# A change to a kernel

A Trainium2 kernel in Tile for eight cores. Each change is traced through the code before it is run; then its result is given, and at the end why.

## The reference

~~~python
import numpy as np
import jax
import jax.numpy as jnp
def _softmax(x, axis=-1):
    return jax.nn.softmax(x, axis=axis)
def _gelu(x):
    return jax.nn.gelu(x, approximate=True)
def _silu(x):
    return jax.nn.silu(x)
def _sigmoid(x):
    return jax.nn.sigmoid(x)
def _layernorm(x, axis=-1, eps=1e-05):
    m = jnp.mean(x, axis=axis, keepdims=True)
    v = jnp.var(x, axis=axis, keepdims=True)
    return (x - m) / jnp.sqrt(v + eps)
def _scatter_add(tgt, idx, src, axis=0):
    return tgt.at[idx].add(src)
def _segment_sum(src, seg, n):
    return jax.ops.segment_sum(src, seg, n)
kernel_name = 'mk_prb_d1_jaxref_r8_4e994b'
def setup_float32(seed: int=0):
    np.random.seed(seed)
    _w = jnp.asarray
    def _L0_attn_setup():
        import jax, jax.numpy as jnp
        import numpy as np
        DIM = 128
        HEADS = 16
        HEAD_DIM = DIM // HEADS
        def get_rope_matrix(seq_len: int, dim: int) -> jnp.ndarray:
            half = dim // 2
            inv_freq = 1.0 / 10000.0 ** (jnp.arange(half, dtype=jnp.float32) / half)
            sinusoid = jnp.arange(seq_len, dtype=jnp.float32)[:, None] * inv_freq[None, :]
            return jnp.concatenate([jnp.cos(sinusoid), jnp.sin(sinusoid)], axis=-1)
        key = jax.random.key(0)
        ks = jax.random.split(key, 6)
        B, T, D = (2, 256, DIM)
        scale = 1.0 / np.sqrt(D)
        return {'x': jax.random.normal(ks[0], (B, T, D), dtype=jnp.float32), 'Wq': jax.random.normal(ks[1], (D, D), dtype=jnp.float32) * scale, 'Wk': jax.random.normal(ks[2], (D, D), dtype=jnp.float32) * scale, 'Wv': jax.random.normal(ks[3], (D, D), dtype=jnp.float32) * scale, 'Wo': jax.random.normal(ks[4], (D, D), dtype=jnp.float32) * scale, 'bo': jax.random.normal(ks[5], (D,), dtype=jnp.float32) * 0.01}
    _L0_attn_in = _L0_attn_setup()
    def _L0_ffn_setup():
        import jax, jax.numpy as jnp
        import numpy as np
        NUM_GEMMS = 8
        HIDDEN = 128
        INTER = 512
        key = jax.random.key(0)
        k_x, k_w1, k_b1, k_w2, k_b2 = jax.random.split(key, 5)
        x = jax.random.normal(k_x, (8, 256, HIDDEN), dtype=jnp.float32)
        s1 = 1.0 / np.sqrt(HIDDEN)
        s2 = 1.0 / np.sqrt(INTER)
        W1 = jax.random.uniform(k_w1, (NUM_GEMMS, INTER, HIDDEN), jnp.float32, -s1, s1)
        b1 = jax.random.uniform(k_b1, (NUM_GEMMS, INTER), jnp.float32, -s1, s1)
        W2 = jax.random.uniform(k_w2, (NUM_GEMMS, HIDDEN, INTER), jnp.float32, -s2, s2)
        b2 = jax.random.uniform(k_b2, (NUM_GEMMS, HIDDEN), jnp.float32, -s2, s2)
        return {'x': x, 'W1': W1, 'b1': b1, 'W2': W2, 'b2': b2}
    _L0_ffn_in = _L0_ffn_setup()
    _d = {'L0_attn_x': _L0_attn_in['x'], 'L0_attn_Wq': _L0_attn_in['Wq'], 'L0_attn_Wk': _L0_attn_in['Wk'], 'L0_attn_Wv': _L0_attn_in['Wv'], 'L0_attn_Wo': _L0_attn_in['Wo'], 'L0_attn_bo': _L0_attn_in['bo'], 'L0_ffn_W1': _L0_ffn_in['W1'], 'L0_ffn_b1': _L0_ffn_in['b1'], 'L0_ffn_W2': _L0_ffn_in['W2'], 'L0_ffn_b2': _L0_ffn_in['b2']}
    _x0 = _d['L0_attn_x']
    _d['L0_attn_x'] = jax.random.normal(jax.random.fold_in(jax.random.key(0), 1), (8, 512, 128), dtype=_x0.dtype)
    del _x0
    return _d
def reference_float32(L0_attn_x, L0_attn_Wq, L0_attn_Wk, L0_attn_Wv, L0_attn_Wo, L0_attn_bo, L0_ffn_W1, L0_ffn_b1, L0_ffn_W2, L0_ffn_b2):
    def _L0_attn_ref(x, Wq, Wk, Wv, Wo, bo):
        import jax, jax.numpy as jnp
        import numpy as np
        DIM = 128
        HEADS = 16
        HEAD_DIM = DIM // HEADS
        def get_rope_matrix(seq_len: int, dim: int) -> jnp.ndarray:
            half = dim // 2
            inv_freq = 1.0 / 10000.0 ** (jnp.arange(half, dtype=jnp.float32) / half)
            sinusoid = jnp.arange(seq_len, dtype=jnp.float32)[:, None] * inv_freq[None, :]
            return jnp.concatenate([jnp.cos(sinusoid), jnp.sin(sinusoid)], axis=-1)
        B, T, D = x.shape
        H, hd = (HEADS, HEAD_DIM)
        def split_heads(y):
            return y.reshape(B, T, H, hd).transpose(0, 2, 1, 3)
        q = split_heads(x @ Wq)
        k = split_heads(x @ Wk)
        v = split_heads(x @ Wv)
        rope = get_rope_matrix(T, hd)
        v_r = jnp.einsum('bhnd,sd->bhns', v, rope)
        scores = jax.nn.softmax(jnp.einsum('bhnd,bhmd->bhnm', q, k) / jnp.sqrt(jnp.float32(hd)), axis=-1)
        out = jnp.einsum('bhnm,bhms->bhns', scores, v_r)
        out = jnp.einsum('bhnt,ts->bhns', out, rope)
        out = out.transpose(0, 2, 1, 3).reshape(B, T, D)
        return out @ Wo + bo
    def _L0_ffn_ref(x, W1, b1, W2, b2):
        import jax, jax.numpy as jnp
        import numpy as np
        NUM_GEMMS = 8
        HIDDEN = 128
        INTER = 512
        orig_shape = x.shape
        token_num = int(np.prod(orig_shape[:-1]))
        m = token_num // NUM_GEMMS
        xg = x.reshape(NUM_GEMMS, m, HIDDEN)
        h1 = jnp.einsum('gmh,goh->gmo', xg, W1) + b1[:, None, :]
        h2 = jnp.einsum('gmo,gho->gmh', h1, W2) + b2[:, None, :]
        return h2.reshape(orig_shape)
    x = L0_attn_x
    xn = _layernorm(x, axis=-1)
    x = x + _L0_attn_ref(xn, L0_attn_Wq, L0_attn_Wk, L0_attn_Wv, L0_attn_Wo, L0_attn_bo) + _L0_ffn_ref(xn, L0_ffn_W1, L0_ffn_b1, L0_ffn_W2, L0_ffn_b2)
    return x
_drawn_inputs = setup_float32
def setup_float32(seed=0):
    import zlib
    import numpy as np
    out = dict(_drawn_inputs(seed))
    spreads = {}
    factors = {'L0_attn_bo': 64.0,
     'L0_ffn_W1': 5.414,
     'L0_ffn_b1': 8.0,
     'L0_ffn_W2': 5.129,
     'L0_ffn_b2': 64.0}
    for name, (base, spread) in spreads.items():
        noise = np.random.default_rng([zlib.crc32(name.encode()), seed]).standard_normal(out[name].shape)
        drawn = base * np.exp(spread * noise) if base else spread * noise
        out[name] = jnp.asarray(drawn.astype(out[name].dtype))
    for name, factor in factors.items():
        out[name] = (out[name] * factor).astype(out[name].dtype)
    return out
def setup_inputs():
    return {k: jnp.asarray(v).astype(jnp.bfloat16) for k, v in setup_float32(0).items()}
def reference(**inputs):
    out = reference_float32(**{k: v.astype(jnp.float32) for k, v in inputs.items()})
    return jax.tree.map(lambda v: v.astype(jnp.bfloat16), out)
~~~

## The kernel

This version passes the check below.

~~~python
import numpy as np
import concourse.bass as bass
import concourse.tile as tile
from concourse import mybir
from concourse.libnrt import ArmIdentity
from concourse.kernels.custom_comms.operand import get_peer_info
ALL = ("core_a", "core_b", "hbm")
T, D, H, HD, C = 512, 128, 16, 8, 4
EPS = 1e-5
BLOCKS = ((0, 0, 128), (2, 0, 64), (2, 64, 96), (2, 96, 128))
GROUP = list(range(8))
SAFE = 35.0
def input_shard_spec():
    return {
        "L0_attn_x": (ALL, None, None),
        "L0_ffn_W1": (ALL, None, None),
        "L0_ffn_b1": (ALL, None),
        "L0_ffn_W2": (ALL, None, None),
        "L0_ffn_b2": (ALL, None),
    }
def _rope_gram():
    import ml_dtypes
    half = HD // 2
    inv = (1.0 / 10000.0 ** (np.arange(half, dtype=np.float32) / half)).astype(np.float32)
    ang = np.arange(T, dtype=np.float32)[:, None] * inv[None, :]
    r = np.concatenate([np.cos(ang), np.sin(ang)], axis=-1).astype(np.float64)
    g = np.kron(np.eye(H), r.T @ r)
    hi = g.astype(ml_dtypes.bfloat16)
    lo = (g - hi.astype(np.float64)).astype(ml_dtypes.bfloat16)
    return np.concatenate([hi, lo], axis=1)
def _send_to_rank0(tc, cc, sem, every, y):
    pa_of = {ArmIdentity(k, n=128).logical: ArmIdentity(k, n=128).pa for k in range(128)}
    for arm in tc.SwitchCoreId([mybir.EngineType.Pool], n=128):
        rank = arm.logical % 8
        root = arm.logical - rank
        if rank:
            to = get_peer_info(arm.pa, pa_of[root])
            cc.remote_dma(
                every[:, rank - 1], y, remote_sem=sem, pid=to.peer_pid, routing_id=to.peer_routing_id,
                dma_engine_mask=to.peer_dma_mask,
            )
        else:
            cc.wait_entry_barrier(synchronizes=[every])
            inc = sum(bin(get_peer_info(pa_of[root + r], arm.pa).peer_dma_mask).count("1") for r in range(1, 8))
            cc.wait_inc(sem, inc, acquire=[every])
def kernel(tc, ins, outs):
    nc = tc.nc
    bf, f32 = mybir.dt.bfloat16, mybir.dt.float32
    ACT = mybir.ActivationFunctionType
    ALU = mybir.AluOpType
    ET = mybir.EngineType
    AX = mybir.AxisListType
    V = nc.vector
    x = ins["L0_attn_x"][0, :, :].rearrange("(p c) d -> p c d", c=C)
    out = outs[0]
    gram = nc.inline_tensor(_rope_gram(), name="rope_gram")
    scale = 1.0 / float(np.sqrt(np.float32(HD)))
    with tc.sbuf_pool(name="sb", bufs=1) as sb, tc.psum_pool(name="ps", bufs=3) as ps, tc.psum_pool(
        name="b0", bufs=1
    ) as pb0, tc.psum_pool(name="b1", bufs=1) as pb1:
        def keep(shape, name, dt=bf):
            return sb.tile(shape, dt, name=name)
        x_sb = keep([128, C, D], "x_sb")
        ident = keep([128, 128], "ident")
        cen = keep([128, 128], "cen")
        zero = keep([128, 128], "zero")
        wqkv = keep([128, 3, D], "wqkv")
        wc = keep([128, 2, D], "wc")
        gr = keep([128, 2, D], "gr")
        wo = keep([128, D], "wo")
        w1 = keep([128, 4, D], "w1")
        w2 = keep([128, 512], "w2")
        b1 = keep([128, 4], "b1")
        brow = keep([1, 2, D], "brow")
        every = [keep([128, 7, 2 * D], f"every{i}") for i in range(2)]
        vpad = keep([128, C, 4, 4, 4, HD], "vpad")
        onesp = keep([128, 4, 4, HD], "onesp")
        ones = keep([128, 128], "ones")
        mask = keep([128, 4], "mask", f32)
        heads = keep([128, 32], "heads")
        xT = keep([128, 256], "xT")
        rstdb = keep([128, 2], "rstdb")
        lnv = keep([128, 2], "lnv", f32)
        half = keep([128, 2], "half", f32)
        kraw = keep([128, 2, 256], "kraw", f32)
        epst = keep([128, 1], "epst", f32)
        xn = keep([128, C, D], "xn")
        st = keep([128, C, 6], "st", f32)
        mv = keep([128, C, 2], "mv", f32)
        rstd = keep([128, C], "rstd", f32)
        xnT = keep([128, T], "xnT")
        kT = keep([128, T], "kT")
        qT = keep([128, T], "qT")
        qm = keep([128, 4, T], "qm")
        wo2 = keep([128, D], "wo2")
        wf = keep([128, D], "wf")
        bias = keep([128, D], "bias")
        row0 = keep([128, 128], "row0")
        w2T = keep([128, 4, D], "w2T")
        base = keep([128, C, D], "base", f32)
        sq = keep([128, 2, T], "sq")
        top = keep([64, 1], "top")
        row = keep([1, 64], "row", f32)
        worst = keep([1, 1], "worst", f32)
        flag = keep([1, 1], "flag", mybir.dt.int32)
        nc.scalar.preload_act_table_set("natural_log_exp_and_others")
        nc.sync.dma_start(out=x_sb[:, 0:2], in_=x[:, 0:2])
        nc.sync.dma_start(out=wqkv[:, 0, :], in_=ins["L0_attn_Wk"][:, :])
        nc.sync.dma_start(out=wqkv[:, 1, :], in_=ins["L0_attn_Wq"][:, :])
        nc.sync.dma_start(out=x_sb[:, 2:4], in_=x[:, 2:4])
        nc.sync.dma_start(out=wqkv[:, 2, :], in_=ins["L0_attn_Wv"][:, :])
        nc.sync.dma_start(out=w2[:], in_=ins["L0_ffn_W2"][0, :, :])
        nc.sync.dma_start(out=w1[:], in_=ins["L0_ffn_W1"][0, :, :].rearrange("(c p) h -> p c h", p=128))
        nc.sync.dma_start(out=gr[:], in_=gram[:, :].rearrange("p (t d) -> p t d", t=2))
        nc.sync.dma_start(out=wo[:], in_=ins["L0_attn_Wo"][:, :])
        with nc.allow_non_contiguous_dma(reason="512 bias values, once"):
            nc.sync.dma_start(out=b1[:], in_=ins["L0_ffn_b1"][0, :].rearrange("(c p) -> p c", p=128))
        nc.sync.dma_start(out=brow[:, 0, :], in_=ins["L0_ffn_b2"][:, :])
        nc.sync.dma_start(out=brow[:, 1, :], in_=ins["L0_attn_bo"][:].rearrange("(o d) -> o d", o=1))
        with tc.manual_schedule(engines={ET.Pool}):
            nc.gpsimd.memset(ident[:], 0.0)
            nc.gpsimd.affine_select(
                out=ident[:], in_=ident[:], compare_op=ALU.not_equal, fill=1.0, base=0, pattern=[[-1, 128]],
                channel_multiplier=1,
            )
            for e in every:
                nc.gpsimd.memset(e[:], 0.0)
        with tc.collective(
            replica_groups=[GROUP], shared_outs=[e[:] for e in every], sems=len(BLOCKS)
        ) as cc, tc.manual_schedule(engines={ET.PE, ET.Activation, ET.DVE}):
            V.memset(zero[:], 0.0)
            V.memset(half[:], -0.5)
            V.memset(epst[:], EPS)
            V.memset(ones[:], 1.0)
            V.memset(onesp[:], 0.0)
            for s in range(4):
                V.memset(onesp[:, s, s, :], 1.0)
            V.memset(heads[:], 0.0)
            V.memset(bias[:], 0.0)
            V.memset(row0[:], 0.0)
            V.memset(row0[0:1, :], 1.0)
            V.memset(vpad[:, 0:2], 0.0)
            V.tensor_reduce(
                out=mask[:], in_=ident[:].rearrange("p (j s d) -> p s j d", j=4, s=4), axis=AX.XY, op=ALU.add
            )
            with nc.allow_low_precision("0 and 1"):
                V.tensor_reduce(out=heads[:, 0:H], in_=ident[:].rearrange("p (h d) -> p h d", h=H), axis=AX.X, op=ALU.add)
            V.tensor_scalar(out=cen[:], in0=ident[:], scalar1=-1.0 / D, scalar2=None, op0=ALU.add)
            warm = ps.tile([128, 2, 512], f32, tag="s", name="warm")
            def spin(k, n=128):
                for _ in range(k):
                    nc.tensor.matmul(warm[:, 0, 0:n], zero[:], zero[:, 0:n], start=True, stop=True)
            def hs(hf):
                return slice(hf * 256, hf * 256 + 256)
            def cs2(hf):
                return (2 * hf, 2 * hf + 1)
            def stats(hf):
                for c in cs2(hf):
                    V.bn_stats(out=st[:, c, :], in_=x_sb[:, c, :])
                for c in cs2(hf):
                    V.bn_aggr(out=mv[:, c, :], in_=st[:, c, :])
            def to_rstd(hf):
                c = slice(2 * hf, 2 * hf + 2)
                if hf == 0:
                    nc.scalar.activation(lnv[:], mv[:, c, 1], ACT.Ln, bias=epst[:])
                    nc.scalar.activation(rstd[:, c], lnv[:], ACT.Exp, scale=-0.5)
                else:
                    nc.gpsimd.tensor_scalar(out=rstd[:, c], in0=mv[:, c, 1], scalar1=EPS, scalar2=None, op0=ALU.add)
                    nc.gpsimd.tensor_tensor(out=rstd[:, c], in0=rstd[:, c], in1=half[:], op=ALU.pow)
            def norm(hf):
                for c in cs2(hf):
                    V.tensor_scalar(
                        out=xn[:, c, :], in0=x_sb[:, c, :], scalar1=mv[:, c, 0:1], scalar2=rstd[:, c : c + 1],
                        op0=ALU.subtract, op1=ALU.mult,
                    )
            def put_mask(hf, s):
                V.tensor_scalar(
                    out=qm[:, s, hs(hf)], in0=qT[:, hs(hf)], scalar1=mask[:, s : s + 1], scalar2=None, op0=ALU.mult
                )
            spin(17)
            xT_ps = pb0.tile([128, 256], bf, tag="b0", name="xT_ps")
            for c in range(2):
                nc.tensor.transpose(xT_ps[:, c * 128 : (c + 1) * 128], x_sb[:, c, :], ident[:])
            nc.scalar.copy(xT[:], xT_ps[:])
            stats(0)
            to_rstd(0)
            spin(1)
            for i, (pool, tag) in enumerate(((pb1, "b1"), (ps, "s"))):
                wc_ps = pool.tile([128, D], f32, tag=tag, name="wc_ps")
                nc.tensor.matmul(wc_ps[:], cen[:], wqkv[:, i, :], start=True, stop=True)
                V.tensor_copy(wc[:, i, :], wc_ps[:])
                spin(1)
            V.tensor_copy(rstdb[:], rstd[:, 0:2])
            raw = [pool.tile([128, 256], f32, tag=tag, name="raw_ps") for pool, tag in ((pb0, "b0"), (ps, "s"))]
            for i in range(2):
                nc.tensor.matmul(raw[i][:], wc[:, i, :], xT[:], start=True, stop=True)
                nc.scalar.copy(kraw[:, i, :], raw[i][:])
                spin(1)
            rb = pb1.tile([128, 256], f32, tag="b1", name="rb")
            for c in range(2):
                nc.tensor.matmul(
                    rb[:, c * 128 : (c + 1) * 128], rstdb[:, c : c + 1].broadcast_to([128, 128]), ident[:],
                    start=True, stop=True,
                )
            V.tensor_tensor(out=kT[:, 0:256], in0=kraw[:, 0, :], in1=rb[:], op=ALU.mult)
            V.scalar_tensor_tensor(
                out=qm[:, 0, 0:256], in0=kraw[:, 1, :], scalar=mask[:, 0:1], in1=rb[:], op0=ALU.mult, op1=ALU.mult
            )
            norm(0)
            V.tensor_tensor(out=qT[:, 0:256], in0=kraw[:, 1, :], in1=rb[:], op=ALU.mult)
            spin(6)
            def bank(shape, dt, name):
                return pb1.tile(shape, dt, tag="b1", name=name)
            def transp(t, hf):
                for i, c in enumerate(cs2(hf)):
                    nc.tensor.transpose(t[:, i * 128 : (i + 1) * 128], xn[:, c, :], ident[:])
            def projv(v_ps, hf):
                for i, c in enumerate(cs2(hf)):
                    nc.tensor.matmul(
                        v_ps[:, i].rearrange("p j s d -> p (j s d)"), xnT[:, c * 128 : (c + 1) * 128],
                        wqkv[:, 2, :], start=True, stop=True,
                    )
            def putv(v_ps, hf):
                for s in range(4):
                    V.tensor_copy(vpad[:, 2 * hf : 2 * hf + 2, :, s, s, :], v_ps[:, :, :, s, :])
            def step_x0():
                put_mask(0, 1)
                stats(1)
                to_rstd(1)
                t = bank([128, 256], bf, "xnT0_ps")
                transp(t, 0)
                V.tensor_copy(xnT[:, 0:256], t[:])
                put_mask(0, 2)
                put_mask(0, 3)
            def step_v0():
                v_ps = bank([128, 2, 4, 4, HD], f32, "v0_ps")
                projv(v_ps, 0)
                putv(v_ps, 0)
                norm(1)
                V.memset(vpad[:, 2:4], 0.0)
            def step_x1():
                t = bank([128, 768], bf, "xnT1_ps")
                transp(t, 1)
                for c in range(4):
                    nc.tensor.transpose(t[:, 256 + c * 128 : 384 + c * 128], w2[:, c * 128 : (c + 1) * 128], ident[:])
                V.tensor_copy(xnT[:, 256:512], t[:, 0:256])
                V.tensor_copy(w2T[:].rearrange("p c d -> p (c d)"), t[:, 256:768])
            def step_qk1():
                qk1 = bank([128, 2, 256], f32, "qk1")
                for i in range(2):
                    nc.tensor.matmul(qk1[:, i, :], wqkv[:, i, :], xnT[:, 256:512], start=True, stop=True)
                V.tensor_copy(kT[:, 256:512], qk1[:, 0, :])
                V.tensor_copy(qT[:, 256:512], qk1[:, 1, :])
            def step_v1():
                t = bank([128, 4, D], f32, "v1_ps")
                v_ps = t[:, 0:2].rearrange("p c (j s d) -> p c j s d", j=4, s=4)
                projv(v_ps, 1)
                nc.tensor.matmul(t[:, 2, :], gr[:, 0, :], wo[:], start=True, stop=False)
                nc.tensor.matmul(t[:, 2, :], gr[:, 1, :], wo[:], start=False, stop=True)
                for c in range(4):
                    nc.tensor.matmul(t[:, 3, :], w1[:, c, :], w2T[:, c, :], start=(c == 0), stop=(c == 3))
                putv(v_ps, 1)
                V.tensor_copy(wo2[:], t[:, 2, :])
                V.tensor_copy(wf[:], t[:, 3, :])
                for i, m in enumerate((kT, qT)):
                    V.tensor_tensor(out=sq[:, i, :], in0=m[:], in1=m[:], op=ALU.mult)
            def step_norms():
                n2 = bank([64, T], f32, "n2")
                for i in range(2):
                    nc.tensor.matmul(
                        n2[32 * i : 32 * i + 32, :], heads[:], sq[:, i, :], start=True, stop=True,
                        tile_position=(0, 32 * i), skip_group_check=True,
                    )
                with nc.allow_low_precision("a bound"):
                    V.tensor_reduce(out=top[:], in_=n2[:], axis=AX.X, op=ALU.max)
                for s in range(4):
                    put_mask(1, s)
            def step_flag():
                t = bank([1, 256], f32, "flag_ps")
                bT = t[:, 128:160].bitcast(bf)
                nc.tensor.transpose(bT, top[:], ident[0:64, 0:64])
                for c in range(4):
                    nc.tensor.matmul(t[:, 0:D], b1[:, c : c + 1], w2T[:, c, :], start=(c == 0), stop=False)
                for i in range(2):
                    nc.tensor.matmul(t[:, 0:D], ones[0:1, 0:1], brow[:, i, :], start=False, stop=(i == 1))
                V.tensor_copy(row[:], bT)
                V.tensor_copy(bias[0:1, :], t[:, 0:D])
                V.tensor_tensor(out=row[:, 0:32], in0=row[:, 0:32], in1=row[:, 32:64], op=ALU.mult)
                V.tensor_reduce(out=worst[:], in_=row[:, 0:32], axis=AX.X, op=ALU.max)
                V.tensor_scalar(
                    out=flag[:], in0=worst[:], scalar1=(SAFE / scale) ** 2, scalar2=None, op0=ALU.is_le
                )
            def step_ffn():
                f_ps = bank([128, C, D], f32, "f_ps")
                for c in range(C):
                    nc.tensor.matmul(f_ps[:, c, :], xnT[:, c * 128 : (c + 1) * 128], wf[:], start=True, stop=False)
                    nc.tensor.matmul(f_ps[:, c, :], row0[:], bias[:], start=False, stop=True)
                V.tensor_tensor(out=base[:], in0=f_ps[:], in1=x_sb[:], op=ALU.add)
            def safe_attention(tiles, pts):
                vn = keep([128, C, 128], "vn")
                hm = keep([128, H], "hm", f32)
                av = keep([128, T], "av", f32)
                avb = keep([128, T], "avb")
                V.tensor_copy(hm[:], heads[:, 0:H])
                for c in range(C):
                    for s in range(4):
                        V.tensor_copy(
                            vn[:, c].rearrange("p (j s d) -> p j s d", j=4, s=4)[:, :, s, :], vpad[:, c, :, s, s, :]
                        )
                V.memset(av[:], 0.0)
                with tc.For_i(0, H, 1) as h:
                    qh = keep([128, T], "qh")
                    V.tensor_scalar(out=qh[:], in0=qT[:], scalar1=hm[:, bass.ds(h, 1)], scalar2=None, op0=ALU.mult)
                    o = ps.tile([128, T], f32, tag="s", name="o_ps")
                    for c in range(C):
                        cols = slice(c * 128, (c + 1) * 128)
                        sp = pb1.tile([128, T], f32, tag="b1", name="row_ps")
                        nc.tensor.matmul(sp[:], qh[:, cols], kT[:], start=True, stop=True)
                        nmx = sb.tile([128, 1], f32, tag="nmx", bufs=2, name="nmx")
                        rs = sb.tile([128, 1], f32, tag="rs", bufs=2, name="rs")
                        pr = sb.tile([128, T], bf, tag="pr", bufs=2, name="pr")
                        V.tensor_reduce(out=nmx[:], in_=sp[:], axis=AX.X, op=ALU.max)
                        V.tensor_scalar(out=nmx[:], in0=nmx[:], scalar1=-scale, scalar2=None, op0=ALU.mult)
                        nc.scalar.activation(pr[:], sp[:], ACT.Exp, bias=nmx[:], scale=scale, accum_out=rs[:])
                        V.reciprocal(rs[:], rs[:])
                        V.tensor_scalar(out=pr[:], in0=pr[:], scalar1=rs[:], scalar2=None, op0=ALU.mult)
                        tp = pb1.tile([128, C, 128], bf, tag="b1", name="tp_ps")
                        prT = sb.tile([128, C, 128], bf, tag="prT", bufs=2, name="prT")
                        for m in range(C):
                            nc.tensor.transpose(tp[:, m, :], pr[:, m * 128 : (m + 1) * 128], ident[:])
                        V.tensor_copy(prT[:], tp[:])
                        for m in range(C):
                            nc.tensor.matmul(o[:, cols], vn[:, m, :], prT[:, m, :], start=(m == 0), stop=(m == C - 1))
                    V.scalar_tensor_tensor(
                        out=av[:], in0=o[:], scalar=hm[:, bass.ds(h, 1)], in1=av[:], op0=ALU.mult, op1=ALU.add
                    )
                V.tensor_copy(avb[:], av[:])
                yp = pb1.tile([128, C, D], f32, tag="b1", name="ysafe_ps")
                for c in range(C):
                    nc.tensor.matmul(yp[:, c, :], avb[:, c * 128 : (c + 1) * 128], wo2[:], start=True, stop=True)
                V.tensor_tensor(out=base[:], in0=yp[:], in1=base[:], op=ALU.add)
                V.memset(wo2[:], 0.0)
                V.memset(qm[:], 0.0)
                V.memset(accs[0][:, 0, :], 0.0)
                V.memset(accs[0][:, 1, :], 1.0)
                for t in tiles:
                    V.memset(t[:], 0.0)
                for pt in pts:
                    V.memset(pt[:], 1.0)
            def width(b):
                return 2 * (BLOCKS[b][2] - BLOCKS[b][1])
            groups = []
            for b in range(len(BLOCKS)):
                per = 512 // width(b)
                if per < C:
                    todo = [(s, c) for c0 in range(0, C, per) for s in range(4) for c in range(c0, c0 + per)]
                else:
                    k = per // C
                    todo = [(s, c) for s0 in range(0, 4, k) for c in range(C) for s in range(s0, s0 + k)]
                for i in range(0, len(todo), per):
                    groups.append((b, todo[i : i + per], i == 0, i + per == len(todo)))
            accs = {}
            def scores(g, spins):
                b, sc, _, _ = g
                bc, p0, p1 = BLOCKS[b]
                tiles = [ps.tile([128, 2, len(sc), width(b)], f32, tag="s", name="sps") for _ in range(2)]
                for _ in range(spins):
                    nc.tensor.matmul(
                        tiles[0][:, 0].rearrange("p i n -> p (i n)")[:, 0:128], zero[:], zero[:], start=True, stop=True,
                        skip_group_check=True,
                    )
                runs = [(i, s, c) for i, (s, c) in enumerate(sc) if i == 0 or c != sc[i - 1][1]]
                k = len(sc) // len(runs)
                for jp in range(2):
                    for i, s, c in runs:
                        for jj in range(2):
                            j = 2 * jp + jj
                            q = qm[32 * j : 32 * j + 32, s : s + k, bc * 128 : bc * 128 + 256]
                            nc.tensor.matmul(
                                tiles[jp][:, jj, i : i + k, :].rearrange("p s (c q) -> p s c q", c=2),
                                kT[32 * j : 32 * j + 32, c * 128 : (c + 1) * 128],
                                q.rearrange("p s (c q) -> p s c q", c=2)[:, :, :, p0:p1],
                                start=True, stop=True, tile_position=(32 * j, 0),
                            )
                return tiles
            def exps(g, tiles, cuts=(1, 1)):
                pts = []
                for t, cut in zip(tiles, cuts):
                    pt = sb.tile(list(t.shape), bf, tag="pt", bufs=6, name="pt")
                    w = t.shape[2] // cut
                    for i in range(0, t.shape[2], w):
                        nc.scalar.activation(pt[:, :, i : i + w], t[:, :, i : i + w], ACT.Exp, scale=scale)
                    pts.append(pt)
                return pts
            def pv(g, pts, by_pair=False):
                b, sc, first, last = g
                n = width(b)
                if b not in accs:
                    pool, tag = (pb0, "b0") if b % 2 == 0 else (pb1, "b1")
                    accs[b] = pool.tile([128, 2, n], f32, tag=tag, name="acc")
                acc = accs[b]
                for js in ((0, 1), (2, 3)) if by_pair else (range(4),):
                    for i, (s, c) in enumerate(sc):
                        for kind in range(2):
                            for j in js:
                                lhsT = vpad[:, c, j, s] if kind == 0 else onesp[:, s]
                                nc.tensor.matmul(
                                    acc[32 * j : 32 * j + 32, kind, :],
                                    lhsT.rearrange("p q d -> p (q d)"),
                                    pts[j // 2][:, j % 2, i, :],
                                    start=first and i == 0 and kind == 0,
                                    stop=last and i == len(sc) - 1,
                                    skip_group_check=True,
                                    tile_position=(0, 32 * j),
                                )
            def epilogue(b):
                bc, p0, p1 = BLOCKS[b]
                w = p1 - p0
                n = 2 * w
                acc = accs[b]
                rt = keep([128, n], f"rt{b}", f32)
                onT = keep([128, n], f"onT{b}")
                if b == len(BLOCKS) - 1:
                    lt = keep([128, n], "lt", f32)
                    nc.scalar.activation(lt[:], acc[:, 1, :], ACT.Ln)
                    nc.scalar.activation(rt[:], lt[:], ACT.Exp, scale=-1.0)
                else:
                    V.reciprocal(rt[:], acc[:, 1, :])
                V.tensor_tensor(out=onT[:], in0=acc[:, 0, :], in1=rt[:], op=ALU.mult)
                def rest():
                    yp = (pb0 if b % 2 == 0 else pb1).tile([128, 2, D], f32, tag=f"b{b % 2}", name="y_ps")
                    y = keep([128, 2, D], f"y{b}")
                    for c in range(2):
                        nc.tensor.matmul(
                            yp[p0:p1, c, :], onT[:, c * w : (c + 1) * w], wo2[:], start=True, stop=True,
                            skip_group_check=True, tile_position=(0, p0),
                        )
                    V.tensor_tensor(out=y[p0:p1], in0=yp[p0:p1], in1=base[p0:p1, bc : bc + 2, :], op=ALU.add)
                    yf = y[p0:p1].rearrange("p c d -> p (c d)")
                    box = every[min(b, 1)]
                    _send_to_rank0(tc, cc, cc.sems[b], box[p0:p1], yf)
                    dst = out[:, :, :].rearrange("r (p c) d -> p r (c d)", c=C)[p0:p1, :, bc * D : (bc + 2) * D]
                    nc.sync.dma_start(out=dst[:, 0, :], in_=yf)
                    nc.sync.dma_start(out=dst[:, 1:8, :], in_=box[p0:p1])
                return rest
            steps = [step_x0, step_v0, step_x1, step_qk1, step_v1, step_norms, step_flag, step_ffn]
            prev = None
            later = {}
            safe = None
            for gi, g in enumerate(groups):
                tiles = scores(g, (2, 8, 0, 0, 0, 0, 0, 0)[gi] if gi < 8 else 2)
                if gi == 8:
                    with tc.If(safe == 0):
                        safe_attention(tiles, prev[1])
                pts = exps(g, tiles, (1, 2) if gi == len(groups) - 1 else (1, 1))
                if gi == 7:
                    safe = nc.values_load(flag[0:1, 0:1], min_val=0, max_val=1)
                for f in later.pop(gi, []) + steps[gi : gi + 1]:
                    f()
                if prev is not None:
                    pv(*prev)
                    if prev[0][3]:
                        later.setdefault(gi + (2 if prev[0][0] < 2 else 1), []).append(epilogue(prev[0][0]))
                prev = (g, pts)
            pv(*prev, by_pair=True)
            epilogue(prev[0][0])()
~~~

## The check

Each version is built for the chip and then run in the instruction-level simulator with its race detector on. The run must end, and the outputs must be finite and agree with the reference within bounds. A version can fail by a data race, a semaphore race, a deadlock, NaN or inf, wrong values, a read of memory that it has not written, or a refusal by the build. The simulator fills memory that was never written with NaN and refuses most reads of bytes that still belong to an earlier tile. Tile gives a tile its slot at its first write; tiles of one tag take their slots in the order in which the code first writes them, while other ready work may be reordered; a deadlock over slots is found when the kernel is built.

## Change 1, to the kernel above

~~~diff
--- before.py
+++ after.py
@@ -7,7 +7,7 @@
 ALL = ("core_a", "core_b", "hbm")
 T, D, H, HD, C = 512, 128, 16, 8, 4
 EPS = 1e-5
-BLOCKS = ((0, 0, 128), (2, 0, 64), (2, 64, 96), (2, 96, 128))
+BLOCKS = ((0, 0, 128), (2, 0, 96), (2, 96, 128))
 GROUP = list(range(8))
 SAFE = 35.0
 def input_shard_spec():
@@ -344,7 +344,7 @@
                 V.memset(accs[0][:, 0, :], 0.0)
                 V.memset(accs[0][:, 1, :], 1.0)
                 for t in tiles:
-                    V.memset(t[:], 0.0)
+                    V.memset(t, 0.0)
                 for pt in pts:
                     V.memset(pt[:], 1.0)
             def width(b):
@@ -363,11 +363,12 @@
             def scores(g, spins):
                 b, sc, _, _ = g
                 bc, p0, p1 = BLOCKS[b]
-                tiles = [ps.tile([128, 2, len(sc), width(b)], f32, tag="s", name="sps") for _ in range(2)]
+                n = len(sc) * width(b)
+                banks = [ps.tile([128, 2, 512], f32, tag="s", name="sps") for _ in range(2)]
+                tiles = [t[:, :, 0:n].rearrange("p j (i n) -> p j i n", i=len(sc)) for t in banks]
                 for _ in range(spins):
                     nc.tensor.matmul(
-                        tiles[0][:, 0].rearrange("p i n -> p (i n)")[:, 0:128], zero[:], zero[:], start=True, stop=True,
-                        skip_group_check=True,
+                        banks[0][:, 0, 0:128], zero[:], zero[:], start=True, stop=True, skip_group_check=True
                     )
                 runs = [(i, s, c) for i, (s, c) in enumerate(sc) if i == 0 or c != sc[i - 1][1]]
                 k = len(sc) // len(runs)
~~~

### Trace

1. Hunks in order.
 - `BLOCKS` goes from four entries to three: `(2, 0, 96)` replaces `(2, 0, 64)` and `(2, 64, 96)`. It touches `width`, `groups`, `accs`, the b0/b1 tags, `sems=len(BLOCKS)`, `cc.sems[b]`, `every[min(b, 1)]` and the schedule in `later`.
 - `V.memset(t, 0.0)` replaces `V.memset(t[:], 0.0)` in `safe_attention`.
 - `scores` allocates `banks` of [128, 2, 512] f32 under tag "s", and `tiles` become sliced, rearranged views.
 - The spin matmul now writes `banks[0][:, 0, 0:128]`.

2. Group lists.
 - Block 0 has width 256 and `per = 2 < 4`, so 16 items make 8 groups, indices 0 to 7.
 - Block 1 has width 192 and `per = 512 // 192 = 2`, so the first branch gives (s, c0), (s, c0+1) pairs: 8 groups, indices 8 to 15.
 - Block 2 has width 64, `per = 8` and `k = 2`: 2 groups, indices 16 and 17.
 - Total is 18, and `gi` runs 0 to 17. `i + per == len(todo)` is met in each block, since 2 and 8 divide 16.

3. PSUM layout of `banks`. Does a 384-column half cross a bank?
 - Each [128, 2, 512] f32 tile is 4096 bytes, two banks. Half `jj` starts at column 512·jj, and n = 2·192 = 384 stays inside its 2 KiB bank.
 - A score matmul writes columns 0..191 or 192..383 of that bank.
 - Row tiles j = 2jp and 2jp+1 still go to different banks, which the Trainium skill's PSUM page requires of concurrent row tiles.
 - Three bufs take 6 banks; b0 and b1 take one each, 8 in all. This closes.

4. Views. Is any column read unwritten?
 - `exps` reads `t[:, :, i:i+w]` over 2×192 columns, all written by i = 0, 1 and jj = 0, 1. Columns 384..511 are outside the view.
 - In the last group len(sc) = 8 and cut 2 gives w = 4.
 - `memset(t, 0.0)` receives the access pattern itself: f32, on VectorE into PSUM, legal. Closed.

5. Accumulators. Does [128, 2, 192] fit a bank, and do the start flags hold?
 - It is 1536 bytes. `start` is set only for the first kind-0 matmul of each quadrant; kind 1 finds cleared bits at other columns and overwrites. The skill's first-matmul-only idiom covers this.

6. Operands of the 96-partition block. `yp[p0:p1, c, :]` with p0 = 0 and M = 96 starts at column tile 0. VectorE would work from partition 0, and 96 partitions split evenly over 16 DMA engines. Nothing illegal appears, provided `rest` is issued.

7. When is each `rest` issued? The line is `later.setdefault(gi + (2 if prev[0][0] < 2 else 1), []).append(epilogue(prev[0][0]))`, consumed only by `later.pop(gi, [])` inside the loop.
 - Block 0: its last group is 7, so `pv` runs at gi = 8 and `rest` goes to later[10]. It is popped at gi = 10.
 - Block 1: its last group is 15, so `pv` runs at gi = 16. `prev[0][0]` is 1, which is below 2, so `rest` goes to later[18].
 - Block 2: its last group is 17, handled after the loop by `epilogue(prev[0][0])()`, which calls `rest` directly.

8. Is later[18] ever popped? The loop ends at gi = 17 and no line after it touches `later`. In the old list block 1 ended at group 11, giving later[14], and block 2 ended at 13, giving later[15], with gi up to 15. The new entry is lost.

9. What goes missing? For b = 1, `epilogue` still emits the reciprocal and `onT`, but `rest` holds the `wo2` matmul, the `base` add, `_send_to_rank0` and both output DMAs. For partitions 0..95, the columns `2*D:4*D` of `dst` are never written. Block 0 covers chunks 0 and 1, and block 2 covers only partitions 96..127 of chunks 2 and 3. No other line writes `out`. Those output bytes keep the NaN fill.

10. Does something stop the run earlier?
 - `cc.sems[1]` has neither an increment nor a wait, since sender and waiter are both in the missing `rest`; no wait is left unmet.
 - Slot b0 goes acc0, yp at gi = 10, acc2 at gi = 17, then the last yp; each is read before the next. Slot b1 goes from `f_ps` to acc1 at gi = 9, with no later user. No slot cycle.
 - The missing DMA reads nothing, so no on-chip read of unwritten memory results. How the collective treats an unused semaphore is not shown.

11. Forecast: the build and run should finish, with part of the output never stored. This is certain on every schedule, because the Python loop fixes it. Unwritten output filled with NaN fails the finiteness test; finite wrong values would follow only if the output buffer were pre-filled otherwise.

Verdict before the run: it produces NaN or inf (chance of passing: 2 in 100).

### Result

The version gave wrong values.

~~~text
AssertionError: relative error 6.102730e-01 > 2e-2
assert 0.610273029710623 < 0.02
~~~

## Trying a fix

Step 8 found it: block 1's `rest` in later[18] is never popped. The missing store covers 96 of 128 partitions in two of four chunks, 0.375 of `out`. If those bytes count as zeros, the relative error is about sqrt(0.375) = 0.612, near the message's 0.610273 against 0.02.

~~~diff
--- before.py
+++ after.py
@@ -462,5 +462,5 @@
                     pv(*prev)
                     if prev[0][3]:
-                        later.setdefault(gi + (2 if prev[0][0] < 2 else 1), []).append(epilogue(prev[0][0]))
+                        later.setdefault(gi + (2 if prev[0][0] < len(BLOCKS) - 2 else 1), []).append(epilogue(prev[0][0]))
                 prev = (g, pts)
             pv(*prev, by_pair=True)
~~~

Block 0 keeps its delay of 2 and is popped at 10; block 1 now goes to later[17], which the last iteration pops. Its `y_ps` takes slot b1 after `acc` 1 was read, while `acc` 2 uses b0, so no slot cycle appears. The 96-partition matmul, send and stores are built for the first time, with their 7-peer count on `cc.sems[1]`. They start at partition 0, which keeps that risk small. Chance of passing: 90 in 100.

The patched version passed the check.

The run confirms that block 1's `rest` is issued at `gi` = 17 and that the 96-partition matmul, send and stores pass; the patched version was not run on a chip. The patch cures the fault and keeps the three blocks. It gives up one iteration of block 1's delay. Popping what is left in `later` after the loop is another place to mend (not tried).

## Why change 1 failed

A deferred closure runs only if its key is a `gi` that the loop still reaches: `later.pop(gi, [])` is the sole consumer, and nothing drains the dictionary afterwards. The rule comes from the code.

Before the change the fixed test `prev[0][0] < 2` suited four blocks: block 1 was followed by two more of two groups each. A delay of two puts the key three groups past the block's last one, so it stayed inside the loop. The change leaves only two groups after block 1.

A chip would run the same program, without those stores, so its output would be wrong too (not run).

The trace in hindsight. Steps 7 and 8 found the lost `rest`, and step 9 the missing stores. The miss is in step 9, "Those output bytes keep the NaN fill", which step 11 carried into the verdict of NaN or inf. Step 9 also names the wrong view: `2*D:4*D` are columns of `out` in its `(c d)` form, while `dst` is already cut to those columns.

The check says that the simulator fills "memory that was never written" with NaN; the trace assumed that this reaches an external output which no DMA stored. The run gave a finite relative error, so the values compared were finite. The printed text does not state how output buffers start. The missing share would have given the size of error to expect if they start at zero, and the trace did not form it. Step 11 named finite wrong values as the alternative but ranked it second.

Step 10 is right about b0. Its list for b1 is incomplete: between `f_ps` and acc1 it skips `row_ps`, `tp_ps` and `ysafe_ps`, which `safe_attention` writes under tag b1 inside the `If` at `gi` = 8. Both versions reached the comparison, so no slot deadlock came of it. "With no later user" holds for the failing version only because block 1's `y_ps` is never made; in the patched version it follows acc1 in b1.

To carry over. When a change alters the number or length of blocks in a loop that defers work by index, compute every deferred key against the last trip. A store that is dropped this way can show up as finite wrong values rather than NaN.
